# A change to a kernel

A Trainium2 kernel in raw Bass. Each change is traced through the code before it is run; then its result is given, and at the end why.

## The inputs

From the reference program:

~~~python
kernel_name = 'mk_decoder_preln_d1_seqx_r8_5a46d4'
~~~

The reference program's inputs, by name, type and shape:

~~~text
x: float32 [32, 128, 128]
ctx_1024: float32 [32, 128, 128]
L0_attn_W_attn: float32 [384, 128]
L0_attn_b_attn: float32 [384]
L0_attn_W_proj: float32 [128, 128]
L0_attn_b_proj: float32 [128]
L0_xattn_Wk: float32 [128, 128]
L0_xattn_Wv: float32 [128, 128]
L0_xattn_bv: float32 [128]
L0_xattn_Wq: float32 [128, 128]
L0_xattn_bq: float32 [128]
L0_xattn_Wo: float32 [128, 128]
L0_xattn_bo: float32 [128]
L0_ffn_router_w: float32 [8, 128]
L0_ffn_w_gate: float32 [8, 128, 256]
L0_ffn_w_up: float32 [8, 128, 256]
L0_ffn_w_down: float32 [8, 256, 128]
L0_ffn_sw_gate: float32 [128, 256]
L0_ffn_sw_up: float32 [128, 256]
L0_ffn_sw_down: float32 [256, 128]
L0_ffn_gate_w: float32 [1, 128]
~~~

## The kernel

This version passes the check below. Parts that the changes do not touch are left out, as marked.

~~~python
from contextlib import ExitStack
import concourse.bass as bass
from concourse import mybir
fp32 = mybir.dt.float32
fp32r = mybir.dt.float32r
bf16 = mybir.dt.bfloat16
u32 = mybir.dt.uint32
ALU = mybir.AluOpType
ACT = mybir.ActivationFunctionType
AX = mybir.AxisListType
B = 32
T = 128
C = 128
NH = 16
HD = C // NH
GB = 4
NG = B // GB
HJ = 4
NJ = NH // HJ
HR = 3 * HD
KR = HJ * HR
VW = 32
E = 8
FF = 256
NE = E + 1
# ... lines 26 to 32 left out
SPARE = E - 1
XROWS = E * REG + SPARE * T
TRASH = 2 * B * T
RW = 132
RK = 33
# ... lines 38 to 98 stand in the diff
FIRST_SLOT = -max(ahead for _, ahead, _, _ in ORDER)
END_SLOT = B - min(ahead for name, ahead, _, _ in ORDER if name not in LATE)
def timeline(s):
    out = []
    for name, ahead, part, which in ORDER:
        b = s + ahead
        if 0 <= b < LATE.get(name, B) and (which is None or b % GB == which):
            out.append((name, b // GB if name in GROUP_STAGES else b) + (() if part is None else (part,)))
    return out
SHARED = 4
# ... lines 109 to 119 stand in the diff
    for item in [x for s in range(FIRST_SLOT, END_SLOT) for x in timeline(s)]:
        name = item[0]
        if name not in BANK:
            continue
        bank = BANK[name][item[2]] if name == "project" else BANK[name]
        fill[item] = (bank, count[bank])
# ... lines 126 to 131 stand in the diff
    with ctx:
        def sb(name, shape, dt=fp32):
            return ctx.enter_context(nc.sbuf_tensor(name, shape, dt))
        def sem(name):
# ... lines 136 to 162 stand in the diff
        qa = sb("qa", [C, T])
        cm = sb("cm", [T, 2, C])
        xneg = sb("xneg", [T, 1])
# ... lines 166 to 169 left out
        xrow = sb("xrow", [T, 2, 2, GB, RW])
# ... lines 171 to 194 left out
        tab = sb("tab", [T, 4, E])
        tabrow = sb("tabrow", [1, 2, 128], u32)
        padpos = sb("padpos", [T, E], u32)
# ... lines 198 to 213 stand in the diff
        wM = sb("wM", [C, C])
        bqA = sb("bqA", [C, 1])
        bias1 = sb("bias1", [T, C])
        bias2 = sb("bias2", [T, C])
        wd = sb("wd", [128, NE, FT, C])
        flat = probs[:].rearrange("p r h t -> p (r h t)")
        raw = flat[:, 0:12 * C].rearrange("p (k c) -> p k c", c=C)
# ... lines 221 to 228 stand in the diff
        ids = sb("ids", [T, 1], u32)
        ramps = sb("ramps", [T, 32], u32)
        wgs_raw = flat[:, 3072:3072 + 2 * FF]
# ... lines 232 to 244 stand in the diff
        xh = vflat[:, 768:1536].rearrange("p (n f) -> p n f", n=3)
        xhT = flat[:, 3 * FT * 512:3 * FT * 512 + 768].rearrange("p (n f) -> p n f", n=3)
        ybuf = ctx_t
# ... lines 248 to 255 stand in the diff
        ctx_loaded = [sem(f"ctx_loaded{i}") for i in range(4)]
# ... lines 257 to 276 stand in the diff
        rows_copied = sem("rows_copied"); pool_const = sem("pool_const"); padded = sem("padded"); pad_in = sem("pad_in")
        tables = sem("tables"); table_ready = sem("table_ready"); pad_ready = sem("pad_ready")
        tabled = sem("tabled"); route_step = sem("route_step"); consts_cast = sem("consts_cast"); wgs_in = sem("wgs_in")
        wgs_split = sem("wgs_split"); wgu_hi_done = sem("wgu_hi_done"); wgu_split = sem("wgu_split")
        xb_split = sem("xb_split"); xb_hi_done = sem("xb_hi_done")
        gate_done = sem("gate_done"); up_done = sem("up_done"); silu_done = sem("silu_done"); h_ready = sem("h_ready")
        down_done = sem("down_done"); mixed = sem("mixed")
# ... lines 284 to 290 left out
        class Waits:
# ... lines 292 to 294 left out
            def ge(self, s, n):
                if n > self.passed.get(s, 0):
                    self.engine.wait_ge(s, n)
                    self.passed[s] = n
# ... lines 299 to 302 left out
            def bank_filled(self, item):
                bank, n = FILL[item]
                self.ge(filled[bank], n + 1)
                return PM[bank], drained[bank]
            def bank_read(self, item):
                if item[1] < 0:
# ... lines 309 to 314 stand in the diff
                        if name in stages:
                            stages[name](*args)
        def put_bank(item):
            return filled[FILL[item][0]]
        @block.sync
        def _(sp):
            w = Waits(sp)
            sp.dma_start(res[:, 0:GB, :], x[0:GB].rearrange("b t c -> t b c")).then_inc(x_in[0], 16)
            sp.dma_start(wa, W_attn.rearrange("(k p) c -> p k c", p=128)).then_inc(w_in, 16)
            sp.dma_start(cols[:, 0:1], b_attn[2 * C:3 * C].rearrange("(p a) -> p a", a=1)).then_inc(w_in, 16)
            sp.dma_start(cols[:, 1:2], bv.rearrange("(p a) -> p a", a=1)).then_inc(w_in, 16)
            sp.dma_start(cols[:, 2:3], bq.rearrange("(p a) -> p a", a=1)).then_inc(w_in, 16)
# ... lines 327 to 334 stand in the diff
            for e in range(NE):
                sp.dma_start(wd[:, e, :, :], (w_down[e] if e < E else sw_down).rearrange("(k p) c -> p k c", p=128))\
                    .then_inc(wd_in, 16)
            for k, m in enumerate((sw_gate, sw_up)):
                sp.dma_start(wgs_raw[:, k * FF:(k + 1) * FF], m).then_inc(wgs_in, 16)
            def turn_x2(b):
                if b + 4 >= B:
                    return
# ... lines 343 to 371 stand in the diff
                    sp.dma_start(wgu_raw[e // 4][:, e % 4, k * FF:(k + 1) * FF], m).then_inc(wgu_in[e // 4], 16)
            sp.wait_ge(pad_ready, 2)
            for j in range(SPARE):
                sp.dma_start(xs[E * REG + j * T:E * REG + (j + 1) * T, :], padrow[:, E + j, :]).then_inc(pad_in, 16)
            sp.wait_ge(pad_in, 16 * SPARE)
            sp.wait_ge(tables, 1)
            for e in range(E):
                row = sp.value_load(padpos[0:1, e:e + 1], min_val=0, max_val=XROWS - T)
# ... lines 380 to 402 left out
        def _(pool):
            w = Waits(pool)
            steps = [0]
            def step(ins):
                steps[0] += 1
                ins.then_inc(pool_step, 1)
                pool.wait_ge(pool_step, steps[0])
# ... lines 410 to 417 left out
            def const(ins):
                consts[0] += 1
                ins.then_inc(const_ready, 1)
                pool.wait_ge(const_ready, consts[0])
# ... lines 422 to 430 left out
            diagonal(ident16)
            const(pool.memset(causal[:], 0.0))
            const(pool.affine_select(out=causal[:], in_=causal[:], compare_op=ALU.is_ge, fill=MASKED, base=0,
# ... lines 434 to 444 stand in the diff
                                     pattern=[[1, 128]], channel_multiplier=-1))
            const(pool.memset(ones16[:], 1.0))
            const(pool.memset(xrow[:, :, :, :, C + 2:RW], 0.0))
# ... lines 448 to 453 left out
            pool.iota(ramps[:], pattern=[[128, 32]], base=0, channel_multiplier=0).then_inc(const_ready, 1)
            def norm_x(g):
                if g > 0:
                    norm_x_rows(g)
                part = res[:, g * GB:(g + 1) * GB, :]
                w.ge(x_normed, g + 1)
                if g == 0:
# ... lines 461 to 485 stand in the diff
                                   pattern=[[0, HJ], [1, T]], channel_multiplier=-1).then_inc(probs_ready, 1)
            def attn_out(b):
                w.bank_read(("attn_out", b))
                w.bank_read(("xout", b - 4))
# ... lines 490 to 500 stand in the diff
                pool.indirect_dma_start(out=ys, out_offset=bass.IndirectOffsetOnAxis(ap=xload_i[:, i % XL, C + 1:C + 2], axis=0),
                                        in_=ybuf[:, i % 4, :], in_offset=None).then_inc(y_written[i % 4], 16)
            for g in range(NG):
# ... lines 504 to 508 left out
        def _(pe):
            w = Waits(pe)
            pe.wait_ge(const_ready, FIRST_CONSTS)
            pe.wait_ge(w_in, 16 * W_LOADS)
            for k in range(3):
# ... lines 514 to 527 stand in the diff
            pe.matmul(PM[3][:, 2 * C:3 * C], bcol[:, 1, :], woT[:], start=True, stop=False)
            pe.matmul(PM[3][:, 2 * C:3 * C], one_row[:], rows[:, 1, :], start=False, stop=True).then_inc(filled[3], 1)
            def turn_x(g):
                bank = w.bank_free(("turn_x", g))
                w.ge(x_normed, g + 1)
                for u in range(GB):
# ... lines 534 to 577 stand in the diff
                w.bank_read(("project_v", b))
                for j in range(NJ):
                    for i in range(HJ):
                        h = j * HJ + i
                        mm = pe.matmul(bank[VW * i:VW * (i + 1), j * T:(j + 1) * T], vst[:, b % 4, h, :],
                                       probs[:, b % 2, h, :], start=True, stop=True, skip_group_check=True)
                mm.then_inc(put_bank(("values", b)), 1)
            def tall_sums(b):
                bank = w.bank_free(("tall_sums", b))
                w.bank_read(("values", b))
                for j in range(NJ):
                    mm = pe.transpose(bank[:, j * T:(j + 1) * T], yu[:, j * T:(j + 1) * T], ident[:])
                mm.then_inc(put_bank(("tall_sums", b)), 1)
            def turn_y(b):
# ... lines 592 to 640 left out
            def gate_up(g):
# ... lines 642 to 650 left out
                for f in range(FT):
                    w.ge(h_ready, FT * (g - 1) + f + 1)
                    for dst, col, done in ((PS[f], f * 128, gate_done), (PT[f], FF + f * 128, up_done)):
                        for r, (a, m) in enumerate(((wgs_hi, xT_hi), (wgs_hi, xT_lo), (wgs_lo, xT_hi))):
                            mm = pe.matmul(dst[:], a[:, col:col + 128], m[:, k, :], start=(r == 0), stop=(r == 2))
                        mm.then_inc(done, 1)
            def down(g):
# ... lines 658 to 665 left out
                for f in range(FT):
                    for t in range(GB):
                        mm = pe.matmul(PM[g % 2][:, t * C:(t + 1) * C], h_all[:, g % 2, f, t * T:(t + 1) * T],
# ... lines 669 to 675 stand in the diff
            for g in range(1, AHEAD):
                gate_up(g)
                down(g - 1)
            pe.wait_ge(tables, 2)
            for k in range(2):
                mm = pe.matmul(PM[2][0:1, k * 128:(k + 1) * 128], tab[:, 2 + k, 0:1], ident[:], start=True, stop=True)
# ... lines 682 to 739 left out
        def _(act):
# ... lines 741 to 746 left out
            def turn_max(b):
                bank, drain = w.bank_filled(("turn_max", b))
                w.ge(max_placed, 16 * b)
                act.activation(max_rows[:], bank[0:NH, 0:T], ACT.Copy).then_inc(drain, 1)
            def rstd_x(g):
                w.ge(x_stats, g + 1)
                if g == 0:
                    act.wait_ge(const_ready, FIRST_CONSTS)
                act.activation(ln1[:], mv1[:, :, 1], ACT.Ln, bias=eps[:, 0:1]).then_inc(x_ln, 1)
                w.ge(x_ln, g + 1)
# ... lines 757 to 778 stand in the diff
                w.bank_read(("tall_sums", b - 1))
                act.activation(yu[:], bank[:], ACT.Copy).then_inc(drain, 1)
            def turn_y(b):
                bank, drain = w.bank_filled(("turn_y", b))
                w.bank_read(("attn_out", b - 1))
                act.activation(ynT[:], bank[:, 0:T], ACT.Copy).then_inc(drain, 1)
            def rstd_xattn(b):
# ... lines 786 to 789 left out
            def turn_x2(b):
                bank, drain = w.bank_filled(("turn_x2", b))
# ... lines 792 to 815 left out
            def route(g):
                act.wait_ge(centred, g + 1)
                act.activation(mx9[:], mx9[:], ACT.Exp).then_inc(route_exped, 1)
            def split(g):
                w.ge(up_done, FT * (g - 1))
                act.activation(xT_hi[:, g % 2, :], x3T[:, g * GB * T:(g + 1) * GB * T], ACT.Copy).then_inc(xb_hi_done, 1)
            def silus(g):
                for f in range(FT):
                    act.wait_ge(gate_done, FT * g + f + 1)
                    w.ge(h_ready, FT * (g - 1) + f + 1)
                    act.activation(silu[:, f, :], PS[f][:], ACT.Silu).then_inc(silu_done, 1)
            def weights(n):
                for e in (2 * n, 2 * n + 1):
# ... lines 829 to 841 stand in the diff
                    split(g + 2)
            def round_x(i):
                act.wait_ge(xe_turned, i + 1)
                w.ge(xe_gated, i - 3)
                act.activation(xe_hi[:, i % 4, :], PT[i % 2][:, 0:T], ACT.Copy).then_inc(xe_hi_done, 1)
# ... lines 847 to 866 left out
        def _(dve):
            w = Waits(dve)
            steps = [0]
            def step(ins):
                steps[0] += 1
                ins.then_inc(dve_step, 1)
                dve.wait_ge(dve_step, steps[0])
            def group_stats(g):
# ... lines 875 to 878 left out
                for u in range(GB):
                    ins = dve.bn_stats(st1[:, u, :], res[:, g * GB + u, :])
                ins.then_inc(x_part, 1)
                w.ge(x_part, g + 1)
                w.ge(x_normed, g)
                for u in range(GB):
# ... lines 885 to 912 stand in the diff
            dve.tensor_copy(bias1[:], PM[3][:, C:2 * C])
            dve.tensor_copy(bias2[:], PM[3][:, 2 * C:3 * C]).then_inc(drained[3], 1)
            dve.wait_ge(drained[3], 1)
            dve.memset(rsum[:], 0.0).then_inc(setup_done, 1)
            def late_setup():
                dve.wait_ge(const_ready, CONSTS + STORES + ROUTE_CONSTS)
# ... lines 919 to 921 left out
                step(dve.tensor_copy(wgs_hi[:], wgs_raw))
                dve.tensor_tensor(wgs_lo[:], wgs_raw, wgs_hi[:].bitcast(fp32), ALU.subtract).then_inc(wgs_split, 1)
# ... lines 924 to 958 stand in the diff
                heads = bank[:].rearrange("p (h v) -> p h v", v=VW)
                dve.reciprocal(ysum[:].rearrange("p (h a) -> p h a", a=1), heads[:, :, HD:HD + 1]).then_inc(y_inverse, 1)
# ... lines 961 to 967 left out
            def attn_out(b):
                bank, drain = w.bank_filled(("attn_out", b))
# ... lines 970 to 972 left out
                dve.tensor_tensor(x1[:, b % 4, :], bank[:, 0:C], one(b), ALU.add).then_inc(drain, 1)
                w.bank_read(("attn_out", b))
                dve.bn_stats(st2[:], x1[:, b % 4, :]).then_inc(x1_part, 1)
# ... lines 976 to 981 stand in the diff
                dve.reduce_max(xneg[:], bank[:, 0:T], axis=AX.X, negate=True).then_inc(xneg_ready, 1)
            def turn_xprobs(b):
                w.bank_read(("xscores", b))
                dve.reciprocal(xinv[:], xsum[:, b % 2, :]).then_inc(x_inverse, 1)
            def xout(b):
                bank, drain = w.bank_filled(("xout", b))
# ... lines 988 to 1074 left out
            def split(g):
                dve.wait_ge(xb_hi_done, g + 1)
                w.ge(up_done, FT * (g - 1))
                dve.tensor_tensor(xT_lo[:, g % 2, :], x3T[:, g * GB * T:(g + 1) * GB * T], xT_hi[:, g % 2, :].bitcast(fp32), ALU.subtract)\
                    .then_inc(xb_split, 1)
# ... lines 1080 to 1085 left out
            def mix(g):
                dve.wait_ge(down_done, g + 1)
                for t in range(GB):
                    part = res[:, g * GB + t, :]
                    ins = dve.scalar_tensor_tensor(out=part, in0=PM[g % 2][:, t * C:(t + 1) * C], scalar=cwg[:, g * GB + t:g * GB + t + 1],
                                                   in1=part, op0=ALU.mult, op1=ALU.add)
                ins.then_inc(mixed, 1)
            def weights(n):
                for e in (2 * n, 2 * n + 1):
# ... lines 1095 to 1102 stand in the diff
            table()
            for g in range(1, AHEAD):
                if g + 1 <= AHEAD:
# ... lines 1106 to 1174 left out
~~~

## The check

Each version is built for the chip and then run in the instruction-level simulator with its race detector on. The run must end, and the outputs must be finite and agree with the reference within bounds. A version can fail by a data race, a semaphore race, a deadlock, NaN or inf, wrong values, a read of memory that it has not written, or a refusal by the build. The simulator fills memory that was never written with NaN and refuses most reads of bytes that still belong to an earlier tile.

## Change 1, to the kernel above

~~~diff
--- before.py
+++ after.py
@@ -38,61 +38,46 @@
 AHEAD = 3
 XL = 8
 ORDER = [
+    ("turn_ffn", -7, None, None),
+    ("scores", 0, None, None),
+    ("causal", 0, 0, None),
+    ("causal", 0, 1, None),
+    ("causal", 0, 2, None),
+    ("causal", 0, 3, None),
+    ("weights", -35, None, None),
     ("turn_x", 2, None, 0),
-    ("turn_ffn", -7, None, None),
-    ("stacks", 1, None, 0),
+    ("gate_up", -37, None, None),
+    ("turn_y", -3, None, None),
+    ("turn_x2", -4, None, None),
+    ("rstd_ffn", -6, None, None),
     ("rstd_x", 3, None, 0),
-    ("scores_t", -2, 2, None),
-    ("turn_max", -1, None, None),
-    ("scores_t", -2, 3, None),
     ("xscores", -5, None, None),
+    ("project", 2, 0, 0),
+    ("project", 2, 1, 0),
+    ("attn_out", -3, None, None),
+    ("norm_x_stats", 4, None, 0),
+    ("project_v", 1, None, None),
+    ("norm_ffn", -6, None, None),
+    ("norm_x", 3, None, 0),
+    ("route", -11, None, 0),
+    ("rstd_xattn", -3, None, None),
+    ("scores_t", -1, None, None),
+    ("exps", -1, 0, None),
+    ("exps", -1, 1, None),
+    ("exps", -1, 2, None),
+    ("exps", -1, 3, None),
+    ("split", -36, None, None),
+    ("turn_xprobs", -5, None, None),
+    ("norm_xattn", -3, None, None),
+    ("scatter", -13, 0, None),
+    ("scatter", -13, 1, None),
+    ("xproject", -4, None, None),
     ("router", -7, None, None),
-    ("stack_lo", 1, None, 3),
-    ("stack_lo", 1, None, 1),
-    ("stack_lo", 1, None, 2),
-    ("stack_lo", 1, None, 0),
-    ("scores", 0, 0, None),
-    ("project_v", 1, None, 2),
-    ("turn_y", -3, None, None),
-    ("project", 2, 5, 0),
-    ("turn_x2", -4, None, None),
-    ("stacks", 2, None, 3),
-    ("norm_x", 3, None, 0),
-    ("stacks", 2, None, 2),
-    ("project_v", 1, None, 0),
-    ("scores", 0, 1, None),
-    ("project_v", 1, None, 1),
-    ("stacks", 2, None, 1),
-    ("scatter", -12, 0, None),
-    ("rstd_ffn", -6, None, None),
-    ("attn_out", -3, None, None),
-    ("turn_xprobs", -5, None, None),
+    ("turn_max", 0, None, None),
+    ("xout", -5, None, None),
     ("values", -2, None, None),
-    ("project", 2, 1, 0),
-    ("project", 2, 3, 0),
-    ("project_v", 2, None, 3),
-    ("project", 2, 6, 0),
-    ("rstd_xattn", -3, None, None),
-    ("norm_ffn", -6, None, None),
-    ("norm_x_stats", 4, None, 0),
-    ("norm_xattn", -3, None, None),
-    ("scores", 0, 2, None),
-    ("scores", 0, 3, None),
-    ("project", 2, 0, 0),
-    ("xproject", -4, None, None),
-    ("scores_t", -1, 0, None),
-    ("project", 2, 4, 0),
-    ("project", 2, 2, 0),
-    ("project", 2, 7, 0),
-    ("xout", -5, None, None),
-    ("scores_t", -1, 1, None),
     ("tall_sums", -2, None, None),
-    ("scatter", -12, 1, None),
-    ("weights", -35, None, None),
-    ("split", -36, None, None),
-    ("gate_up", -37, None, None),
-    ("route", -11, None, 0),
-    ("ranks", -11, None, 0),
+    ("ranks", -12, None, 0),
 ]
 LATE = {"weights": NJ, "split": 2, "gate_up": 1}
 GROUP_STAGES = ("norm_x_stats", "rstd_x", "norm_x", "turn_x", "project", "route", "ranks")
@@ -109,11 +94,9 @@
 ROUTE_CONSTS = 4 + 2 * E + 4
 CONSTS = 8
 FIRST_CONSTS = 4
-STORES = 3
-W_LOADS = 16
-BANK = {"turn_xprobs": 1, "turn_x": 2, "turn_y": 1, "xproject": 2, "attn_out": 2, "values": 0,
-        "xscores": 2, "turn_ffn": 1, "xout": 3, "turn_max": 3, "project_v": 3, "tall_sums": 0,
-        "router": 1, "turn_x2": 0, "ranks": 0, "project": (0, 1, 1, 3, 3, 3, 2, 2)}
+STORES = 2
+W_LOADS = 15
+BANK = {"turn_xprobs": 3, "turn_x": 2, "turn_y": 1, "xproject": 2, "attn_out": 2, "values": 0, "xscores": 3, "turn_ffn": 1, "xout": 3, "turn_max": 3, "project_v": 1, "tall_sums": 0, "router": 1, "turn_x2": 0, "ranks": 2, "project": (1, 2)}
 SETUP_FILLS = (1, 1, 1, 1)
 def bank_fills():
     count, fill = list(SETUP_FILLS), {}
@@ -126,6 +109,14 @@
         count[bank] += 1
     return fill, count
 FILL, FILLS = bank_fills()
+def scores_before():
+    before, last = {}, None
+    for item in [x for s in range(FIRST_SLOT, END_SLOT) for x in timeline(s)]:
+        if item[0] in ("scores", "scores_t"):
+            before[item] = last
+            last = item
+    return before
+BEFORE = scores_before()
 def build(nc, x, ctx_in, W_attn, b_attn, W_proj, b_proj, Wk, Wv, bv, Wq, bq, Wo, bo, router_w,
           w_gate, w_up, w_down, sw_gate, sw_up, sw_down, gate_w, rope, lo_sign, out):
     ctx = ExitStack()
@@ -136,27 +127,29 @@
             return ctx.enter_context(nc.semaphore(name))
         res = sb("res", [T, B, C])
         x3T = sb("x3T", [C, B * T])
-        t_qk = sb("t_qk", [128, 2 * NJ, GB * T])
-        qk_stack = sb("qk_stack", [128, 4, 2 * NJ, T], fp32r)
+        xn1 = sb("xn1", [T, GB, C])
+        xT = sb("xT", [C, 2, GB * T])
+        qk = sb("qk", [128, 2, 2, GB * T])
+        max_row = sb("max_row", [128, 2, HJ * T], fp32r)
+        one_row4 = sb("one_row4", [128, T], fp32r)
+        xe = sb("xe", [128, 2, 4, T], fp32r)
         wide = sb("wide", [128, 2 * E * 2 * FF], fp32r)
-        q_slots = wide[0:KR + 1, 0:4 * NJ * HJ * T].rearrange("p (r j i t) -> p r j i t", r=4, j=NJ, i=HJ)
+        k_heads = wide[:, 0:2 * HJ * GB * T].bitcast(fp32).rearrange("p (g i t) -> p g i t", g=2, i=HJ)
+        q_heads = wide[:, 2 * HJ * GB * T:].bitcast(fp32).rearrange("p (g i t) -> p g i t", g=2, i=HJ)
         wgu_hi = wide[:, 0:E * 2 * FF].rearrange("p (e f) -> p e f", e=E)
         wgu_lo = wide[:, E * 2 * FF:].rearrange("p (e f) -> p e f", e=E)
-        k_slots = sb("k_slots", [KR, 2, NJ, HJ, T], fp32r)
         negmax = sb("negmax", [T, 2, NH])
         max_rows = sb("max_rows", [NH, T], fp32r)
         probs = sb("probs", [T, 2, NH, T])
         vst = sb("vst", [T, GB, NH, VW])
-        xn1 = sb("xn1", [T, GB, C])
-        xT = sb("xT", [C, GB * T])
+        x1 = sb("x1", [T, 4, C])
+        x1b = sb("x1b", [T, 4, C])
+        yu = sb("yu", [T, NJ * T])
         xT_hi = sb("xT_hi", [C, 2, GB * T], fp32r)
         xT_lo = sb("xT_lo", [C, 2, GB * T], fp32r)
-        yu = sb("yu", [T, NJ * T])
         ysum = sb("ysum", [T, NH])
         yn = sb("yn", [T, C])
         ynT = sb("ynT", [C, T])
-        x1 = sb("x1", [T, 4, C])
-        x1b = sb("x1b", [T, 4, C])
         xn2 = sb("xn2", [T, C])
         ctx_t = sb("ctx_t", [T, 4, C])
         xcT = sb("xcT", [C, 2, 2, T])
@@ -198,16 +191,17 @@
         ident = sb("ident", [128, 128])
         ident16 = sb("ident16", [128, 128], bf16)
         causal = sb("causal", [T, HJ, T], bf16)
-        lo_rows = sb("lo_rows", [KR, 2])
         eps = sb("eps", [T, 1])
-        ropes = sb("ropes", [KR, 2, T])
-        bqk = sb("bqk", [KR, 2 * NJ])
+        ropes = sb("ropes", [128, 2, T])
+        bqk = sb("bqk", [128, 2])
         wr = sb("wr", [NE, C])
         cols = sb("cols", [C, 3])
         rows = sb("rows", [1, 4, C])
+        brow = sb("brow", [1, 2, C])
+        rope4 = sb("rope4", [HD // 2, 2, T])
+        rope_rows = sb("rope_rows", [HD // 2, 128])
         one_row = sb("one_row", [1, 128])
-        wqk_hi = sb("wqk_hi", [C, 2 * NJ, KR], fp32r)
-        wqk_lo = sb("wqk_lo", [C, 2 * NJ, KR], fp32r)
+        wqk = sb("wqk", [C, 2, C])
         wvT = sb("wvT", [C, C]); wpT = sb("wpT", [C, C]); woT = sb("woT", [C, C])
         wrT = sb("wrT", [C, NE])
         wA = sb("wA", [C, C])
@@ -221,8 +215,6 @@
         wa = raw[:, 0:3, :]
         wsq = raw[:, 3:8, :]
         bcol = raw[:, 8:10, :]
-        wqkT = raw[:, 10:12, :]
-        brow = flat[0:1, 12 * C:12 * C + 2 * NJ * KR].rearrange("p (k r) -> p k r", r=KR)
         h_all = flat[:, 0:2 * FT * 512].rearrange("p (r f t) -> p r f t", r=2, f=FT)
         silu = flat[:, 2 * FT * 512:3 * FT * 512].rearrange("p (f t) -> p f t", f=FT)
         kcol = sb("kcol", [T, 1])
@@ -232,13 +224,12 @@
         ramp32 = sb("ramp32", [T, 32])
         ypair = x3T[:].rearrange("p (b c) -> p b c", b=B)
         wgu_raw = [m[:, 0:4 * 2 * FF].rearrange("p (e f) -> p e f", e=4) for m in (vst[:].rearrange("p u h v -> p (u h v)"), flat)]
-        t_flat = t_qk[:].rearrange("p a t -> p (a t)")
-        xload = t_flat[:, 0:XL * RW].rearrange("p (n c) -> p n c", c=RW)
-        xload_i = xload.bitcast(u32)
-        padrow = t_flat[:, XL * RW:(XL + E + SPARE) * RW].rearrange("p (n c) -> p n c", c=RW)
-        padrow_i = padrow.bitcast(u32)
-        xe_hi = qk_stack[:, 0, 0:4, :]
-        xe_lo = qk_stack[:, 0, 4:8, :]
+        xload = sb("xload", [T, XL, RW])
+        xload_i = xload[:].bitcast(u32)
+        padrow = sb("padrow", [T, E + SPARE, RW])
+        padrow_i = padrow[:].bitcast(u32)
+        xe_hi = xe[:, 0]
+        xe_lo = xe[:, 1]
         yload = wide[:, 0:B * 2 * C].bitcast(fp32).rearrange("p (b r) -> p b r", b=B)
         vflat = vst[:].rearrange("p u h v -> p (u h v)")
         xsilu = vflat[:, 0:768].rearrange("p (n f) -> p n f", n=3)
@@ -248,8 +239,8 @@
         cmp32 = vflat[:, 1536:1536 + E * 32].rearrange("p (e k) -> p e k", e=E)
         xs = nc.dram_tensor("xs", (XROWS, RW), fp32).ap()
         ys = nc.dram_tensor("ys", (TRASH + (E + SPARE) * T, C), fp32).ap()
-        PS = [ctx.enter_context(nc.psum_tensor(f"ps_scores{i}", [T, 512], fp32)) for i in range(2)]
-        PT = [ctx.enter_context(nc.psum_tensor(f"ps_scores_t{i}", [T, 512], fp32)) for i in range(2)]
+        SC = [ctx.enter_context(nc.psum_tensor(f"ps_scores{i}", [T, 512], fp32)) for i in range(NJ)]
+        PS, PT = SC[0:2], SC[2:4]
         PM = [ctx.enter_context(nc.psum_tensor(f"ps_shared{i}", [T, 512], fp32)) for i in range(SHARED)]
         x_in = [sem("x_in0"), sem("x_in1")]
         w_in = sem("w_in"); wd_in = sem("wd_in"); wgu_in = [sem("wgu_in0"), sem("wgu_in1")]
@@ -257,20 +248,19 @@
         out_written = sem("out_written")
         filled = [sem(f"bank_filled{i}") for i in range(SHARED)]
         drained = [sem(f"bank_drained{i}") for i in range(SHARED)]
-        const_ready = sem("const_ready"); pool_step = sem("pool_step"); setup_done = sem("setup_done")
-        dve_step = sem("dve_step"); q_cleared = sem("q_cleared"); ones_set = sem("ones_set"); act_step = sem("act_step")
+        const_ready = sem("const_ready"); arranged = sem("arranged"); pool_step = sem("pool_step"); setup_done = sem("setup_done")
+        dve_step = sem("dve_step"); heads_cleared = sem("heads_cleared"); ones_set = sem("ones_set"); act_step = sem("act_step")
         x_stats = sem("x_stats"); x_rstd = sem("x_rstd"); x_centred = sem("x_centred"); x_normed = sem("x_normed")
-        x_part = sem("x_part"); x_ln = sem("x_ln"); xhi_done = sem("xhi_done"); xT_split = sem("xT_split")
+        x_part = sem("x_part"); x_ln = sem("x_ln");
         xbias_added = sem("xbias_added")
-        rounded = sem("rounded"); stacked = sem("stacked");
-        q_slotted = [sem(f"q_slotted{i}") for i in range(4)]; k_slotted = [sem(f"k_slotted{i}") for i in range(4)]
+        k_placed = [sem("k_placed0"), sem("k_placed1")]; q_placed = [sem("q_placed0"), sem("q_placed1")]
         scored = sem("scored"); maxed = sem("maxed"); scored_t = sem("scored_t")
         max_placed = sem("max_placed"); exped = sem("exped"); probs_ready = sem("probs_ready")
         y_inverse = sem("y_inverse")
         x1_part = sem("x1_part"); x1_stats = sem("x1_stats"); x1_ln = sem("x1_ln"); x1_rstd = sem("x1_rstd")
         x1b_ready = sem("x1b_ready"); xn2_ready = sem("xn2_ready"); xneg_ready = sem("xneg_ready")
         x_inverse = sem("x_inverse")
-        x2_part = sem("x2_part"); x2_stats = sem("x2_stats"); x2_ln = sem("x2_ln"); x2_rstd = sem("x2_rstd"); x2_centred = sem("x2_centred")
+        x2_part = sem("x2_part"); x2_stats = sem("x2_stats"); x2_ln = sem("x2_ln"); x2_rstd = sem("x2_rstd");
         xn3_ready = sem("xn3_ready");
         topped = sem("topped"); centred = sem("centred"); route_exped = sem("route_exped")
         ranked = sem("ranked"); routed = sem("routed"); scattered = [[sem(f"scattered{p}{u}") for u in range(GB)] for p in range(2)]
@@ -309,6 +299,10 @@
                     return
                 bank, n = FILL[item]
                 self.ge(drained[bank], n + 1)
+            def scores_free(self, item):
+                if BEFORE[item] is not None:
+                    name, b = BEFORE[item]
+                    self.ge(maxed if name == "scores" else exped, NJ * (b + 1))
             def run(self, stages):
                 for s in range(FIRST_SLOT, END_SLOT):
                     for name, *args in timeline(s):
@@ -327,8 +321,7 @@
             sp.dma_start(rows[:, 0, :], b_proj.rearrange("(a n) -> a n", a=1)).then_inc(w_in, 16)
             sp.dma_start(rows[:, 1, :], bo.rearrange("(a n) -> a n", a=1)).then_inc(w_in, 16)
             sp.dma_start(rows[:, 2:4, :], b_attn[0:2 * C].rearrange("(a k n) -> a k n", a=1, k=2)).then_inc(w_in, 16)
-            sp.dma_start(ropes[:], rope).then_inc(w_in, 16)
-            sp.dma_start(lo_rows[:], lo_sign).then_inc(w_in, 16)
+            sp.dma_start(rope4[:], rope[0:HD // 2]).then_inc(w_in, 16)
             sp.dma_start(res[:, GB:B, :], x[GB:B].rearrange("b t c -> t b c")).then_inc(x_in[1], 16)
             for u in range(4):
                 sp.dma_start(ctx_t[:, u, :], ctx_in[u]).then_inc(ctx_loaded[u], 16)
@@ -343,29 +336,20 @@
                 w.bank_read(("turn_x2", b))
                 sp.dma_start(ctx_t[:, b % 4, :], ctx_in[b + 4])\
                     .then_inc(ctx_loaded[b % 4], 16)
-            def stack_lo(b):
-                w.ge(stacked, b + 1)
-                if b < 4:
-                    sp.wait_ge(const_ready, CONSTS + STORES)
-                    sp.wait_ge(ones_set, 1)
-                w.ge(scored, NJ * (b - 1))
+            def project(g, n):
+                w.bank_read(("project", g, n))
+                if g < 2:
+                    sp.wait_ge(heads_cleared, 2 * g + n + 1)
+                w.ge(scored_t, NJ * GB * (g - 1))
+                heads, placed = ((k_heads, k_placed), (q_heads, q_placed))[n]
                 for i in range(HJ):
-                    r = slice(HR * i, HR * (i + 1))
-                    sp.dma_start(k_slots[r, b % 2, :, i, :].bitcast(fp32), qk_stack[r, b % 4, NJ:, :].bitcast(fp32)).then_inc(k_slotted[b % 4], 16)
-                w.ge(scored_t, NJ * (b - 3))
-                if b < 4:
-                    sp.wait_ge(q_cleared, b + 1)
-                for i in range(HJ):
-                    r = slice(HR * i, HR * (i + 1))
-                    sp.dma_start(q_slots[r, b % 4, :, i, :].bitcast(fp32), qk_stack[r, b % 4, 0:NJ, :].bitcast(fp32)).then_inc(q_slotted[b % 4], 16)
+                    sp.dma_start(heads[i:128:HJ, g % 2, i, :], qk[i:128:HJ, g % 2, 1 - n, :]).then_inc(placed[g % 2], 16)
             def turn_max(b):
                 w.bank_read(("turn_max", b))
-                if b < 4:
-                    sp.wait_ge(q_cleared, b + 1)
-                w.ge(scored_t, NJ * (b - 3))
-                sp.dma_start(q_slots[KR:KR + 1, b % 4].rearrange("p j i t -> p (j i) t").bitcast(fp32), max_rows[:].bitcast(fp32))\
-                    .then_inc(max_placed, 16)
-            w.run(dict(turn_x2=turn_x2, stack_lo=stack_lo, turn_max=turn_max))
+                w.ge(scored_t, NJ * (b - 1))
+                sp.dma_start(max_row[0:128:32, b % 2, :].rearrange("p (i t) -> p i t", i=HJ).bitcast(fp32),
+                             max_rows[:].bitcast(fp32)).then_inc(max_placed, 16)
+            w.run(dict(turn_x2=turn_x2, project=project, turn_max=turn_max))
             w.bank_read(("values", B - 1))
             for e in range(E):
                 for k, m in enumerate((w_gate[e], w_up[e])):
@@ -434,11 +418,10 @@
                                      pattern=[[0, HJ], [-1, T]], channel_multiplier=1))
             assert consts[0] == CONSTS
             norm_x_rows(0)
-            const(pool.memset(k_slots[:].bitcast(fp32), 0.0))
             const(pool.memset(vst[:], 0.0))
             const(pool.memset(vst[:, :, :, HD:HD + 1], 1.0))
             assert consts[0] == CONSTS + STORES
-            pool.memset(qk_stack[KR:KR + 1, :, NJ:, :].bitcast(fp32), 1.0).then_inc(ones_set, 1)
+            pool.memset(one_row4[:].bitcast(fp32), 1.0).then_inc(ones_set, 1)
             pool.wait_ge(ones_set, 1)
             const(pool.memset(tri16[:], 1.0))
             const(pool.affine_select(out=tri16[:], in_=tri16[:], compare_op=ALU.is_gt, fill=0.0, base=0,
@@ -461,25 +444,12 @@
                     pool.wait_ge(setup_done, 1)
                 pool.tensor_tensor(part, part, bias1[:].rearrange("p (a c) -> p a c", a=1).broadcast_to([T, GB, C]), ALU.add)\
                     .then_inc(xbias_added, 1)
-            def norm_xattn(b):
-                w.ge(x1_rstd, b + 1)
-                w.bank_read(("turn_x2", b - 1))
-                pool.tensor_scalar(xn2[:], x1[:, b % 4, :], mv2[:, 0:1], rs2[:, 0:1], ALU.subtract, ALU.mult)\
-                    .then_inc(xn2_ready, 1)
-            def norm_ffn(b):
-                g, u = b // GB, b % GB
-                row = xrow[:, g % 2, 0, u, 0:C]
-                w.ge(x2_rstd, b + 1)
-                w.ge(scattered[g % 2][u], 16 * 2 * (g // 2))
-                pool.tensor_tensor(row, res[:, b, :], mv3[:, 0:1].broadcast_to([T, C]), ALU.subtract).then_inc(x2_centred, 1)
-                w.ge(x2_centred, b + 1)
-                pool.tensor_tensor(row, row, rs3[:, 0:1].broadcast_to([T, C]), ALU.mult).then_inc(xn3_ready, 1)
             def scatter(b, k):
                 g, u = b // GB, b % GB
                 w.ge(routed, g + 1)
                 pool.indirect_dma_start(out=xs, out_offset=bass.IndirectOffsetOnAxis(ap=posu[:, g % 2, k, u:u + 1], axis=0),
                                         in_=xrow[:, g % 2, k, u, :], in_offset=None).then_inc(scattered[g % 2][u], 16)
-            def scores_t(b, j):
+            def exps(b, j):
                 w.ge(exped, NJ * b + j + 1)
                 part = probs[:, b % 2, j * HJ:(j + 1) * HJ, :]
                 pool.affine_select(out=part, in_=part, compare_op=ALU.is_ge, fill=0.0, base=0,
@@ -490,11 +460,10 @@
                 pool.tensor_tensor(x1b[:, b % 4, :], x1[:, b % 4, :], bias2[:], ALU.add).then_inc(x1b_ready, 1)
             def weights(n):
                 if n == 0:
-                    pool.wait_ge(stacked, B)
-                    pool.memset(padrow, 0.0).then_inc(pad_ready, 1)
+                    pool.memset(padrow[:], 0.0).then_inc(pad_ready, 1)
                     pool.wait_ge(pad_ready, 1)
                     pool.iota(padrow_i[:, :, C + 1], pattern=[[T, E + SPARE]], base=TRASH, channel_multiplier=1).then_inc(pad_ready, 1)
-            w.run({"norm_x": norm_x, "norm_xattn": norm_xattn, "norm_ffn": norm_ffn, "scores_t": scores_t,
+            w.run({"norm_x": norm_x, "exps": exps,
                    "attn_out": attn_out, "scatter": scatter, "weights": weights})
             for i in range(TILES):
                 pool.wait_ge(xe_y, i + 1)
@@ -514,14 +483,17 @@
                 pe.transpose(PM[0][:, k * C:(k + 1) * C], wa[:, k, :], ident[:])
             pe.transpose(PM[0][:, 3 * C:4 * C], wsq[:, 0, :], ident[:]).then_inc(filled[0], 1)
             pe.transpose(PM[1][:, 0:C], wsq[:, 4, :], ident[:])
-            pe.wait_ge(dve_step, 1)
-            for k in range(2 * NJ):
-                pe.matmul(PM[1][0:KR, 2 * C + k:2 * C + k + 1], brow[:, k, :], one_row[:, 0:1], start=True, stop=True)
-            pe.transpose(PM[1][:, C:C + NE], wr[:], ident[0:NE, 0:NE]).then_inc(filled[1], 1)
+            pe.transpose(PM[1][:, C:C + NE], wr[:], ident[0:NE, 0:NE])
+            pe.wait_ge(arranged, 2)
+            for k in range(2):
+                mm = pe.matmul(PM[1][:, 2 * C + k:2 * C + k + 1], brow[:, k, :], one_row[:, 0:1], start=True, stop=True)
+            mm.then_inc(filled[1], 1)
             pe.matmul(PM[2][:, 0:C], wsq[:, 3, :], wsq[:, 1, :], start=True, stop=True)
-            pe.matmul(PM[2][:, C:C + 1], wsq[:, 1, :], cols[:, 2:3], start=True, stop=True).then_inc(filled[2], 1)
+            pe.matmul(PM[2][:, C:C + 1], wsq[:, 1, :], cols[:, 2:3], start=True, stop=True)
+            pe.matmul(PM[2][:, 2 * C:4 * C], rope_rows[:], rope4[:].rearrange("p k t -> p (k t)"), start=True, stop=True).then_inc(filled[2], 1)
             pe.wait_ge(drained[0], 1)
             pe.wait_ge(drained[1], 1)
+            pe.wait_ge(dve_step, 1)
             pe.matmul(PM[3][:, 0:C], wsq[:, 2, :], woT[:], start=True, stop=True)
             pe.matmul(PM[3][:, C:2 * C], bcol[:, 0, :], wpT[:], start=True, stop=False)
             pe.matmul(PM[3][:, C:2 * C], one_row[:], rows[:, 0, :], start=False, stop=True)
@@ -534,44 +506,46 @@
                     mm = pe.transpose(bank[:, u * T:(u + 1) * T], xn1[:, u, :], ident[:])
                 mm.then_inc(put_bank(("turn_x", g)), 1)
             def project(g, n):
-                col = (n + NJ) % (2 * NJ)
                 bank = w.bank_free(("project", g, n))
-                w.ge(xT_split, g + 1)
+                w.bank_read(("turn_x", g))
                 if g == 0 and n == 0:
                     pe.wait_ge(setup_done, 1)
-                parts = ((wqk_hi, xT_hi), (wqk_hi, xT_lo), (wqk_lo, xT_hi))
-                for k, (a, m) in enumerate(parts):
-                    mm = pe.matmul(bank[0:KR, :], a[:, col, :], m[:, 0, :], start=(k == 0), stop=(k == 2))
-                mm.then_inc(put_bank(("project", g, n)), 1)
+                pe.matmul(bank[:], wqk[:, 1 - n, :], xT[:, g % 2, :], start=True, stop=True).then_inc(put_bank(("project", g, n)), 1)
             def project_v(b):
                 bank = w.bank_free(("project_v", b))
-                w.ge(xT_split, b // GB + 1)
+                w.bank_read(("turn_x", b // GB))
                 if b < GB:
                     pe.wait_ge(setup_done, 1)
-                pe.matmul(bank[:, 0:C], xT[:, (b % GB) * T:(b % GB + 1) * T], wvT[:], start=True, stop=True)\
+                pe.matmul(bank[:, 0:C], xT[:, b // GB % 2, (b % GB) * T:(b % GB + 1) * T], wvT[:], start=True, stop=True)\
                     .then_inc(put_bank(("project_v", b)), 1)
-            def scores(b, j):
-                n = NJ * b + j
-                w.ge(maxed, n - 1)
-                if n == 0:
+            def scores(b):
+                g, ts = b // GB, slice(b % GB * T, (b % GB + 1) * T)
+                w.scores_free(("scores", b))
+                pe.wait_ge(k_placed[g % 2], 16 * HJ * (g // 2 + 1))
+                w.bank_read(("project", g, 1))
+                for j in range(NJ):
+                    r = slice(32 * j, 32 * (j + 1))
+                    pe.matmul(SC[j][:], qk[r, g % 2, 0, ts], k_heads[r, g % 2, :, ts], start=True, stop=False)
+            def causal_mask(b, j):
+                if b == 0 and j == 0:
                     pe.wait_ge(const_ready, CONSTS)
-                if j == 0:
-                    pe.wait_ge(k_slotted[b % 4], 16 * HJ * (b // 4 + 1))
-                pe.matmul(PS[j % 2][:], ident16[:], causal[:].rearrange("p a t -> p (a t)"), start=True, stop=False)
-                pe.matmul(PS[j % 2][:], qk_stack[0:KR, b % 4, j, :], k_slots[:, b % 2, j].rearrange("p a t -> p (a t)"), start=False, stop=True)\
-                    .then_inc(scored, 1)
+                pe.matmul(SC[j][:], ident16[:], causal[:].rearrange("p a t -> p (a t)"), start=False, stop=True).then_inc(scored, 1)
             def turn_max(b):
                 bank = w.bank_free(("turn_max", b))
                 w.ge(maxed, NJ * (b + 1))
                 pe.transpose(bank[0:NH, 0:T], negmax[:, b % 2, :], ident[:]).then_inc(put_bank(("turn_max", b)), 1)
-            def scores_t(b, j):
-                n = NJ * b + j
-                w.ge(exped, n - 1)
-                if j == 0:
-                    w.ge(max_placed, 16 * (b + 1))
-                    pe.wait_ge(q_slotted[b % 4], 16 * HJ * (b // 4 + 1))
-                pe.matmul(PT[j % 2][:], qk_stack[0:KR + 1, b % 4, NJ + j, :], q_slots[:, b % 4, j].rearrange("p a t -> p (a t)"),
-                          start=True, stop=True).then_inc(scored_t, 1)
+            def scores_t(b):
+                g, ts = b // GB, slice(b % GB * T, (b % GB + 1) * T)
+                w.scores_free(("scores_t", b))
+                w.ge(max_placed, 16 * (b + 1))
+                if b == 0:
+                    pe.wait_ge(ones_set, 1)
+                for j in range(NJ):
+                    pe.matmul(SC[j][:], one_row4[32 * j:32 * j + 1, :], max_row[32 * j:32 * j + 1, b % 2, :], start=True, stop=False)
+                pe.wait_ge(q_placed[g % 2], 16 * HJ * (g // 2 + 1))
+                for j in range(NJ):
+                    r = slice(32 * j, 32 * (j + 1))
+                    pe.matmul(SC[j][:], qk[r, g % 2, 1, ts], q_heads[r, g % 2, :, ts], start=False, stop=True).then_inc(scored_t, 1)
             def values(b):
                 bank = w.bank_free(("values", b))
                 w.ge(probs_ready, NJ * (b + 1))
@@ -669,7 +643,7 @@
                                        wd[:, E, f, :], start=(f == 0 and t == 0), stop=(f == FT - 1 and t == GB - 1),
                                        skip_group_check=True)
                 mm.then_inc(down_done, 1)
-            w.run(dict(turn_x=turn_x, project=project, project_v=project_v, scores=scores, turn_max=turn_max, scores_t=scores_t,
+            w.run(dict(turn_x=turn_x, project=project, project_v=project_v, scores=scores, causal=causal_mask, turn_max=turn_max, scores_t=scores_t,
                        values=values, tall_sums=tall_sums, turn_y=turn_y, attn_out=attn_out, turn_x2=turn_x2,
                        xproject=xproject, xscores=xscores, turn_xprobs=turn_xprobs, xout=xout, turn_ffn=turn_ffn,
                        router=router, ranks=ranks, gate_up=gate_up))
@@ -757,22 +731,18 @@
                 act.activation(rs1[:], ln1[:], ACT.Exp, scale=-0.5).then_inc(x_rstd, 1)
             def turn_x(g):
                 bank, drain = w.bank_filled(("turn_x", g))
-                act.activation(xT_hi[:, 0, :], bank[:], ACT.Copy).then_inc(xhi_done, 1)
-                act.activation(xT[:], bank[:], ACT.Copy).then_inc(drain, 1)
-            def stacks(b):
-                u = b % GB
-                w.bank_read(("project", b // GB, 7))
-                w.ge(scored_t, NJ * (b - 3))
-                act.activation(qk_stack[0:KR, b % 4], t_qk[0:KR, :, u * T:(u + 1) * T], ACT.Copy).then_inc(rounded, 1)
+                for u in range(GB):
+                    w.bank_read(("project_v", GB * (g - 2) + u))
+                act.activation(xT[:, g % 2, :], bank[:], ACT.Copy).then_inc(drain, 1)
             def project_v(b):
                 bank, drain = w.bank_filled(("project_v", b))
                 if b < GB:
                     act.wait_ge(const_ready, CONSTS + STORES)
                 act.activation(vst[:, b % 4, :, 0:HD], bank[:, 0:C].rearrange("p (h d) -> p h d", d=HD), ACT.Copy)\
                     .then_inc(drain, 1)
-            def scores_t(b, j):
+            def exps(b, j):
                 w.ge(scored_t, NJ * b + j + 1)
-                act.activation(probs[:, b % 2, j * HJ:(j + 1) * HJ, :].rearrange("p a t -> p (a t)"), PT[j % 2][:], ACT.Exp)\
+                act.activation(probs[:, b % 2, j * HJ:(j + 1) * HJ, :].rearrange("p a t -> p (a t)"), SC[j][:], ACT.Exp)\
                     .then_inc(exped, 1)
             def values(b):
                 bank, drain = w.bank_filled(("values", b))
@@ -829,13 +799,10 @@
                     act.wait_ge(wgu_in[e // 4], 16 * 2 * 4)
                     act.wait_ge(scored_t, NJ * B)
                     act.activation(wgu_hi[:, e, :], wgu_raw[e // 4][:, e % 4, :], ACT.Copy).then_inc(wgu_hi_done, 1)
-            def first_split(g):
-                w.bank_read(("project", NG - 1, 7))
-                split(g)
-            w.run(dict(turn_max=turn_max, rstd_x=rstd_x, turn_x=turn_x, stacks=stacks, project_v=project_v,
-                       scores_t=scores_t, values=values, turn_y=turn_y, rstd_xattn=rstd_xattn, turn_x2=turn_x2,
+            w.run(dict(turn_max=turn_max, rstd_x=rstd_x, turn_x=turn_x, project_v=project_v, exps=exps,
+                       values=values, turn_y=turn_y, rstd_xattn=rstd_xattn, turn_x2=turn_x2,
                        xproject=xproject, xscores=xscores, turn_xprobs=turn_xprobs, rstd_ffn=rstd_ffn, turn_ffn=turn_ffn,
-                       route=route, weights=weights, split=first_split))
+                       route=route, weights=weights, split=split))
             for g in range(AHEAD):
                 silus(g)
                 if g + 2 <= AHEAD:
@@ -885,28 +852,30 @@
                     ins = dve.bn_aggr(mv1[:, u, :], st1[:, u, :])
                 ins.then_inc(x_stats, 1)
             group_stats(0)
-            def clear(r):
-                dve.memset(q_slots[:, r].bitcast(fp32), 0.0).then_inc(q_cleared, 1)
+            def clear(m):
+                dve.memset(m, 0.0).then_inc(heads_cleared, 1)
             dve.wait_ge(w_in, 16 * W_LOADS)
-            dve.tensor_copy(brow.rearrange("p k (i a d) -> p (k i) a d", i=HJ, a=3),
-                            rows[:, 2:4, :].rearrange("p k (i a d) -> p (k i) a d", a=1, d=HD).broadcast_to([1, 2 * NH, 3, HD]))
             step(dve.tensor_copy(bcol, cols[:, 0:2].rearrange("p (k a) -> p k a", a=1).broadcast_to([C, 2, C])))
-            clear(0)
+            dve.tensor_copy(brow[:].rearrange("a k (r d i) -> a k r d i", r=NJ, i=HJ),
+                            rows[:, 2:4, :].rearrange("a k (r i d) -> a k r d i", r=NJ, i=HJ)).then_inc(arranged, 1)
+            dve.wait_ge(const_ready, FIRST_CONSTS)
+            dve.tensor_copy(rope_rows[:].rearrange("p (n d i) -> p n d i", n=2 * NJ, i=HJ),
+                            ident[0:HD // 2, 0:HD // 2].rearrange("p (n d i) -> p n d i", n=1, i=1)
+                            .broadcast_to([HD // 2, 2 * NJ, HD // 2, HJ])).then_inc(arranged, 1)
+            clear(k_heads[:, 0])
             dve.wait_ge(filled[1], 1)
-            dve.tensor_copy(bqk[:], PM[1][0:KR, 2 * C:2 * C + 2 * NJ])
             dve.tensor_copy(woT[:], PM[1][:, 0:C])
+            dve.tensor_copy(bqk[:], PM[1][:, 2 * C:2 * C + 2])
             dve.tensor_copy(wrT[:], PM[1][:, C:C + NE]).then_inc(drained[1], 1)
             dve.wait_ge(filled[0], 1)
-            dve.tensor_copy(wqkT.rearrange("p k c -> p (k c)"), PM[0][:, 0:2 * C])
+            for k in range(2):
+                dve.tensor_copy(wqk[:, k, :].rearrange("p (r d i) -> p r d i", r=NJ, i=HJ),
+                                PM[0][:, k * C:(k + 1) * C].rearrange("p (r i d) -> p r d i", r=NJ, i=HJ))
             dve.tensor_copy(wvT[:], PM[0][:, 2 * C:3 * C])
             dve.tensor_copy(wpT[:], PM[0][:, 3 * C:4 * C]).then_inc(drained[0], 1)
-            dve.wait_ge(drained[0], 1)
-            wqk = wqkT.rearrange("p k (i a d) -> p (k i) a d", a=1, d=HD).broadcast_to([C, 2 * NH, 3, HD])
-            hi, lo = (m[:].rearrange("p k (i a d) -> p (k i) a d", i=HJ, a=3) for m in (wqk_hi, wqk_lo))
-            step(dve.tensor_copy(hi, wqk))
-            dve.tensor_tensor(lo, wqk, hi.bitcast(fp32), ALU.subtract)
             dve.wait_ge(filled[2], 1)
             dve.tensor_scalar(wA[:], PM[2][:, 0:C], XSCALE, None, ALU.mult)
+            dve.tensor_copy(ropes[:].rearrange("p k t -> p (k t)"), PM[2][:, 2 * C:4 * C])
             dve.tensor_scalar(bqA[:], PM[2][:, C:C + 1], XSCALE, None, ALU.mult).then_inc(drained[2], 1)
             dve.wait_ge(filled[3], 1)
             dve.tensor_copy(wM[:], PM[3][:, 0:C])
@@ -924,35 +893,25 @@
             def norm_x_stats(g):
                 if g > 0:
                     group_stats(g)
-            def turn_x(g):
-                w.bank_read(("turn_x", g))
-                w.ge(xhi_done, g + 1)
-                dve.tensor_tensor(xT_lo[:, 0, :], xT[:], xT_hi[:, 0, :].bitcast(fp32), ALU.subtract).then_inc(xT_split, 1)
             def project(g, n):
                 bank, drain = w.bank_filled(("project", g, n))
-                col = (n + NJ) % (2 * NJ)
-                w.ge(stacked, g * GB)
-                dve.scalar_tensor_tensor(out=t_qk[0:KR, col, :].rearrange("p (u t) -> p u t", u=GB),
-                                         in0=bank[0:KR, :].rearrange("p (u t) -> p u t", u=GB), scalar=bqk[:, col:col + 1],
-                                         in1=ropes[:, col // NJ, :].rearrange("p (a t) -> p a t", a=1).broadcast_to([KR, GB, T]),
+                col = 1 - n
+                w.ge(scored_t, NJ * GB * (g - 1))
+                dve.scalar_tensor_tensor(out=qk[:, g % 2, col, :].rearrange("p (u t) -> p u t", u=GB),
+                                         in0=bank[:].rearrange("p (u t) -> p u t", u=GB), scalar=bqk[:, col:col + 1],
+                                         in1=ropes[:, col, :].rearrange("p (a t) -> p a t", a=1).broadcast_to([128, GB, T]),
                                          op0=ALU.add, op1=ALU.mult).then_inc(drain, 1)
-            def stack_lo(b):
-                u = b % GB
-                w.ge(rounded, b + 1)
-                for k, cs in enumerate((slice(0, NJ), slice(NJ, 2 * NJ))):
-                    part = qk_stack[0:KR, b % 4, cs, :]
-                    ins = dve.scalar_tensor_tensor(out=part, in0=part.bitcast(fp32), scalar=lo_rows[:, k:k + 1],
-                                                   in1=t_qk[0:KR, cs, u * T:(u + 1) * T], op0=ALU.mult, op1=ALU.add)
-                ins.then_inc(stacked, 1)
-                if b == 0:
-                    for r in range(1, 4):
-                        clear(r)
+            def turn_x(g):
+                if g == 0:
+                    clear(q_heads[:, 0])
+                    clear(k_heads[:, 1])
+                    clear(q_heads[:, 1])
                     late_setup()
-            def scores(b, j):
+            def row_max(b, j):
                 w.ge(scored, NJ * b + j + 1)
                 if j == 0:
                     w.bank_read(("turn_max", b - 2))
-                dve.reduce_max(negmax[:, b % 2, j * HJ:(j + 1) * HJ], PS[j % 2][:].rearrange("p (i t) -> p i t", i=HJ),
+                dve.reduce_max(negmax[:, b % 2, j * HJ:(j + 1) * HJ], SC[j][:].rearrange("p (i t) -> p i t", i=HJ),
                                axis=AX.X, negate=True).then_inc(maxed, 1)
             def tall_sums(b):
                 bank, drain = w.bank_filled(("tall_sums", b))
@@ -976,6 +935,17 @@
                 w.ge(x1_part, b + 1)
                 w.ge(xn2_ready, b)
                 dve.bn_aggr(mv2[:], st2[:]).then_inc(x1_stats, 1)
+            def norm_xattn(b):
+                w.ge(x1_rstd, b + 1)
+                w.bank_read(("turn_x2", b - 1))
+                dve.tensor_scalar(xn2[:], x1[:, b % 4, :], mv2[:, 0:1], rs2[:, 0:1], ALU.subtract, ALU.mult)\
+                    .then_inc(xn2_ready, 1)
+            def norm_ffn(b):
+                g, u = b // GB, b % GB
+                w.ge(x2_rstd, b + 1)
+                w.ge(scattered[g % 2][u], 16 * 2 * (g // 2))
+                dve.tensor_scalar(xrow[:, g % 2, 0, u, 0:C], res[:, b, :], mv3[:, 0:1], rs3[:, 0:1], ALU.subtract, ALU.mult)\
+                    .then_inc(xn3_ready, 1)
             def xscores(b):
                 bank, _ = w.bank_filled(("xscores", b))
                 w.bank_read(("xscores", b - 1))
@@ -1095,8 +1065,7 @@
                     dve.wait_ge(wgu_hi_done, e + 1)
                     dve.tensor_tensor(wgu_lo[:, e, :], wgu_raw[e // 4][:, e % 4, :], wgu_hi[:, e, :].bitcast(fp32), ALU.subtract)\
                         .then_inc(wgu_split, 1)
-            w.run(dict(norm_x_stats=norm_x_stats, turn_x=turn_x, project=project, stack_lo=stack_lo,
-                       scores=scores, tall_sums=tall_sums, attn_out=attn_out, xscores=xscores,
+            w.run(dict(norm_x_stats=norm_x_stats, turn_x=turn_x, project=project, causal=row_max, tall_sums=tall_sums, attn_out=attn_out, norm_xattn=norm_xattn, norm_ffn=norm_ffn, xscores=xscores,
                        turn_xprobs=turn_xprobs, xout=xout, router=router, route=route, ranks=ranks, weights=weights, split=split))
             dve.wait_ge(wgu_split, E)
             hidden(0)
~~~

### Trace

1. Hunks in order.
- ORDER, BANK: `project` shrinks from 8 parts to 2, `causal` and `exps` are new, `stacks`/`stack_lo` go. `scatter` moves to -13 and `ranks` to -12. Banks are remapped, STORES becomes 2 and W_LOADS 15.
- `scores_before`: BEFORE chains `scores` and `scores_t`.
- Tensors: `t_qk`, `qk_stack`, `k_slots`, `wqk_hi/lo` go. `qk`, `max_row`, `one_row4`, `xe`, `wqk`, `brow`, `rope4`, `rope_rows` and separate `xload`, `padrow` come. `xT` doubles. `k_heads`/`q_heads` lie in `wide`.
- PSUM: four `SC` banks, with `PS, PT = SC[0:2], SC[2:4]`.
- Semaphores: `arranged`, `heads_cleared`, `k_placed`, `q_placed`.
- SP: `project` DMAs, and `turn_max` into `max_row`.
- Pool: `norm_xattn` and `norm_ffn` leave; `exps` masks.
- PE: setup, project, scores, causal and scores_t.
- ACT: `turn_x`, `exps`, plain `split`.
- DVE: setup copies, clears, `row_max`, and the two norms.

2. Space. Removed bytes per partition: t_qk 16384, qk_stack 16384, k_slots 16384, wqk_hi/lo 6144. Added: xT +2048, qk 8192, max_row 4096, one_row4 512, xe 4096, wqk 1024, brow 1024, rope4 1024, rope_rows 512, xload 4224, padrow 15*132*4 = 7920. The total shrinks. PSUM is 4+4 banks, exactly eight.

3. Constants. One store (`k_slots` memset) leaves the `const` chain, so STORES is 2. The `lo_rows` load goes and `rope4` replaces `ropes`, so 15 loads. Both match.

4. Head layout. `wqk` is permuted "(r i d) -> r d i", so output partition = 32j+4d+i. `heads[i:128:HJ, g % 2, i, :]` takes rows with p%4 = i, and the others stay zero. Contracting rows 32j..32j+31 of `qk` with `k_heads[r, .., i, ts]` keeps only head 4j+i. `n=0` uses `wqk[:, 1]`, writes col 1 and feeds `k_heads`; `n=1` feeds `q_heads` from col 0. `scores` uses q against k_heads, `scores_t` k against q_heads. `brow` and `bqk` use the same permutation.

5. Rope. `rope_rows` column n*16+d*4+i selects row d of four, so head dimension 0..7 reads `rope4` row d%4. This is right if the two halves of the table are equal. The table comes from `rope`, an argument of `build` whose making is not printed, so this stays a small open point.

6. Setup order. Could PE and DVE block each other? DVE does `bcol` (dve_step 1), `brow` (arranged 1), then `dve.wait_ge(const_ready, FIRST_CONSTS)` and `rope_rows` (arranged 2), before `filled[1]`. PE waits arranged 2 before filling bank 1. It waits drained[0], drained[1] and dve_step 1 before bank 3. DVE drains 1, 0, 2, 3 and PE has filled 0, 1, 2 by then. No cycle. Bank 2 holds columns 0..128 and 256..511, within 512. The starts clear bits only, and no group there is still accumulating.

7. Operand legality. The `brow` copy has k, r, d, i after the partition, four free dims, which fits the 4-D layout of the Trainium skill's SBUF page. `rope_rows` has three, with a zero-step source. The row starts 0, 32, 64, 96 are the allowed tile positions. `tensor_scalar` with two fp32 [T,1] scalars is legal.

8. Row tiles. The PSUM page warns that different row tiles may not write one bank at once. Row tile j writes only `SC[j]`: distinct banks. The `causal` matmul uses all 128 rows, which is another tiling mode than that of the 32-row matmuls, and the skill's PSUM page gives the collision for different row tiles of one tiling mode. `one_row4[32 * j:32 * j + 1, :]` is again row tile j into SC[j].

9. SC reuse. The order is scores(0), scores(1), scores_t(0), scores(2), scores_t(1)... scores(1) waits maxed 4, scores_t(0) maxed 8, scores(2) exped 4, and at the end scores_t(31) waits maxed 128 or the preceding entry: at s=32 only scores_t(31) is issued, after scores_t(30) at s=31, so it waits exped 124. The first half of that clause is superseded: the predecessor is scores_t(30). DVE reads SC[j] while PE writes another bank. `gate_up(0)` comes after values(31), which waited probs_ready 128.

10. Head buffers. Clears go k0, q0, k1, q1; SP waits `2 * g + n + 1` = 1, 2, 3, 4. Match. For g=2, SP and DVE wait scored_t 16, meaning blocks 0..3 have finished both products. PE waits 16*4*(g//2+1): 64 for g=0 and 1, 128 for 2 and 3, 256 for g=7. Can another group's increments meet a wait? Group g+2 issues only after scored_t 16(g+1), past every wait of group g. Closed.

11. `max_row`. The DMA for block b needs `bank_read(("turn_max", b))`; ACT waited `max_placed` 16b before rewriting `max_rows`, so only one such DMA is in flight. Slot b%2 was read by scores_t(b-2), covered by `w.ge(scored_t, NJ * (b - 1))`. Row h=4j+i lands at partition 32j, place i. The destination is [4,4,128] against a source of [16,128], 2048 elements each. Does the builder take unequal shapes? The earlier version gave [1,16,128] against [16,128], which differs only by a unit dim, so the question is not fully settled.

12. `xT`. ACT turn_x(2) waits project_v(0..3) drained, and PE's project(0) came before those. PE waits `bank_read(("turn_x", g))`. `vst` and `probs`: ACT passes values(b-4) at slot b-2 before project_v(b) at b-1, and values(b-2) at slot b before exps(b) at b+1.

13. Norms on DVE. norm_xattn(b) at slot b+3 follows attn_out and rstd_xattn of that slot, and turn_x2(b-1) is earlier in it. norm_ffn(b) at b+6 follows xout(b) at b+5 and rstd_ffn(b). Its `scattered` wait needs scatter(b-8), at slot b+5. mv2 and mv3 pass through ACT's semaphore, so no unfenced same-engine read remains.

14. Routing. router(4g+3) at 4g+10, route(g) at 4g+11, ranks(g) at 4g+12, scatter(4g) at 4g+13. END_SLOT becomes 45, and every late stage falls inside. The stage bodies are left out, but route(g+1) is at 4g+15, after ranks(g).

15. Deadlock. Each traced wait names an item earlier in the timeline, or an earlier engine of the same item. SP loads `wgu` after values(31) at slot 33, and weights begin at 35. `wide` is overwritten after scored_t 128, which follows every head read.

16. Late buffers. `padrow` and `xload` now own their bytes, so the dropped `stacked` wait guarded nothing left. `xT_hi` has no earlier user, so `first_split`'s wait is not missed.

17. Weighing. No race, cycle or unwritten read is found. The riskiest new access is the reuse of `k_heads`/`q_heads` by DMA; `w.ge(scored_t, NJ * GB * (g - 1))` closes it. Left over are the `max_row` DMA shapes and the rope halves. The forecast is a pass.

Verdict before the run: it passes the check (chance of passing: 75 in 100).

### Result

The version passed the check.

## Why change 1 passed

A near version deadlocked:

~~~text
DeadlockException: Deadlock detected!
simulate(): machine quiescent with 30 timeline(s) still parked — deadlock:
  core 0 I-10201: parked on SemWait { wait: SyncWait { sync_type: semaphore, id: 112, ant_name: Some("bank_filled1"), wait_mode: sem_ge_imm, wait_value: Some(6), wait_reg: None }, receive_overhead_ns: 7 }
  core 0 I-1646: parked on SemWait { wait: SyncWait { sync_type: semaphore, id: 142, ant_name: Some("exped"), wait_mode: sem_ge_imm, wait_value: Some(5), wait_reg: None }, receive_overhead_ns: 35 }
[cut]
~~~

From that version to this one:

~~~diff
--- before.py
+++ after.py
@@ -129,5 +129,5 @@
         x3T = sb("x3T", [C, B * T])
         xn1 = sb("xn1", [T, GB, C])
-        xT = sb("xT", [C, GB * T])
+        xT = sb("xT", [C, 2, GB * T])
         qk = sb("qk", [128, 2, 2, GB * T])
         max_row = sb("max_row", [128, 2, HJ * T], fp32r)
@@ -511,5 +511,5 @@
                 if g == 0 and n == 0:
                     pe.wait_ge(setup_done, 1)
-                pe.matmul(bank[:], wqk[:, 1 - n, :], xT[:], start=True, stop=True).then_inc(put_bank(("project", g, n)), 1)
+                pe.matmul(bank[:], wqk[:, 1 - n, :], xT[:, g % 2, :], start=True, stop=True).then_inc(put_bank(("project", g, n)), 1)
             def project_v(b):
                 bank = w.bank_free(("project_v", b))
@@ -517,5 +517,5 @@
                 if b < GB:
                     pe.wait_ge(setup_done, 1)
-                pe.matmul(bank[:, 0:C], xT[:, (b % GB) * T:(b % GB + 1) * T], wvT[:], start=True, stop=True)\
+                pe.matmul(bank[:, 0:C], xT[:, b // GB % 2, (b % GB) * T:(b % GB + 1) * T], wvT[:], start=True, stop=True)\
                     .then_inc(put_bank(("project_v", b)), 1)
             def scores(b):
@@ -733,6 +733,6 @@
                 bank, drain = w.bank_filled(("turn_x", g))
                 for u in range(GB):
-                    w.bank_read(("project_v", GB * g - GB + u))
-                act.activation(xT[:], bank[:], ACT.Copy).then_inc(drain, 1)
+                    w.bank_read(("project_v", GB * (g - 2) + u))
+                act.activation(xT[:, g % 2, :], bank[:], ACT.Copy).then_inc(drain, 1)
             def project_v(b):
                 bank, drain = w.bank_filled(("project_v", b))
~~~

The tightest place is ACT's `turn_x(g)`, which must not overwrite `xT` while its readers remain. The line that keeps it both safe and live is `w.bank_read(("project_v", GB * (g - 2) + u))` with `xT[:, g % 2, :]`.

`turn_x(g)` runs at slot 4g-2. ACT itself drains `project_v(b)`, at slot b-1. The blocks now waited for end at 4g-5, drained at slot 4g-6. Negative items return at once. `project(g-2)` precedes those `project_v` matmuls on PE, whose matmuls complete in program order (Trainium skill, TensorE page).

The near version had one `xT` and waited for `GB * g - GB + u`. For g=1 that ends at `project_v(3)`, which ACT drains in the same slot 2 but after `turn_x` in ORDER. ACT waited for its own later instruction.

The message fits. Bank 1 has one setup fill, then `project(0,0)`, `project_v(0)`, `(1)`, `(2)`, then `project(1,0)` as fill 6. I-10201, on `bank_filled1` at 6, is likely DVE's `project(1,0)`, whose matmul needs `turn_x(1)` drained. I-1646, on `exped` at 5, is likely Pool's `exps(1,0)`, behind the same stalled ACT. ACT's own wait is not among the printed lines. The deciding rule, in-order streams, comes from the code's layout and the skill.

On a chip. No chip run of this version is shown, and a pass in the simulator leaves that open.

The trace in hindsight. The forecast was right. Step 12 decided the overwrite side: "ACT turn_x(2) waits project_v(0..3) drained" holds, and those drains fall at slots -1 to 2, before `turn_x(2)` at slot 6. The liveness side was left to step 15's general "names an item earlier in the timeline"; true here, but the slot of this wait, on ACT's own earlier work, was not set out. Step 17 ranked `k_heads`/`q_heads` as riskiest, while the near failure was at `xT`.



The result settles step 5's rope halves for the check's inputs, and step 11's `max_row` DMA shapes for the build and the simulator. Step 14 left its stage bodies open because those lines are left out.

To carry over. When a wait is added so that a buffer can be reused, place the awaited item's slot and order position against the waiter's on the engine that signals it. If the same engine signals it later, the wait never ends; changing the order or giving the buffer another slot can cure it.
